# A change to a kernel

A Trainium2 kernel in raw Bass. Each change is traced through the code before it is run; then its result is given, and at the end why.

## The inputs

From the reference program:

~~~python
kernel_name = 'mk_decoder_postln_d4_seqx_r4_945b3a'
~~~

The reference program's inputs, by name, type and shape:

~~~text
x: float32 [16, 128, 256]
ctx_1024: float32 [16, 128, 256]
L0_attn_qkv_w: float32 [256, 768]
L0_attn_qkv_b: float32 [768]
L0_attn_out_w: float32 [256, 256]
L0_attn_out_b: float32 [256]
L0_attn_proj: float32 [16, 16, 64]
L0_xattn_Wq: float32 [256, 256]
L0_xattn_Wk: float32 [256, 256]
L0_xattn_Wv: float32 [256, 256]
L0_ffn_ln1_w: float32 [256]
L0_ffn_ln1_b: float32 [256]
L0_ffn_in_proj_w: float32 [768, 256]
L0_ffn_in_proj_b: float32 [768]
L0_ffn_out_proj_w: float32 [256, 256]
L0_ffn_out_proj_b: float32 [256]
L0_ffn_ln2_w: float32 [256]
L0_ffn_ln2_b: float32 [256]
L0_ffn_router_w: float32 [8, 256]
L0_ffn_w1: float32 [8, 256, 512]
L0_ffn_w2: float32 [8, 512, 256]
L1_attn_norm_w: float32 [256]
L1_attn_Wq: float32 [256, 256]
L1_attn_Wk: float32 [256, 128]
L1_attn_Wv: float32 [256, 128]
L1_attn_Wo: float32 [256, 256]
L1_attn_gate: float32 []
L1_attn_log_temperature: float32 []
L1_xattn_w: float32 [1, 1, 256]
L1_xattn_u: float32 [1, 1, 256]
L1_ffn_wr: float32 [256]
L1_ffn_br: float32 []
L1_ffn_W1: float32 [8, 256, 1024]
L1_ffn_b1: float32 [8, 1024]
L1_ffn_W2: float32 [8, 1024, 256]
L1_ffn_b2: float32 [8, 256]
L2_attn_qkv_w: float32 [256, 768]
L2_attn_c1: float32 []
L2_attn_c2: float32 []
L2_attn_conv1_w: float32 [4, 1, 3]
L2_attn_gn_g: float32 [4]
L2_attn_gn_b: float32 [4]
L2_attn_conv2_w: float32 [1, 4, 3]
L2_attn_conv2_b: float32 [1]
L2_attn_ch_w1: float32 [256, 64]
L2_attn_ch_b1: float32 [64]
L2_attn_ch_w2: float32 [64, 256]
L2_attn_ch_b2: float32 [256]
L2_attn_proj_w: float32 [256, 256]
L2_attn_proj_b: float32 [256]
L2_xattn_Wq: float32 [256, 256]
L2_xattn_bq: float32 [256]
L2_xattn_Wk: float32 [256, 256]
L2_xattn_bk: float32 [256]
L2_xattn_Wv: float32 [256, 256]
L2_xattn_bv: float32 [256]
L2_xattn_Wo: float32 [256, 256]
L2_xattn_bo: float32 [256]
L2_ffn_router_w: float32 [8, 256]
L2_ffn_router_bias: float32 [8]
L2_ffn_sw1: float32 [256, 512]
L2_ffn_sw3: float32 [256, 512]
L2_ffn_sw2: float32 [512, 256]
L2_ffn_ew1: float32 [8, 256, 256]
L2_ffn_ew2: float32 [8, 256, 256]
L3_attn_in_proj_w: float32 [1024, 256]
L3_attn_conv_w: float32 [512, 1, 4]
L3_attn_conv_b: float32 [512]
L3_attn_x_proj_w: float32 [544, 512]
L3_attn_dt_proj_w: float32 [512, 512]
L3_attn_dt_proj_b: float32 [512]
L3_attn_A_log: float32 [512, 16]
L3_attn_D: float32 [512]
L3_attn_out_proj_w: float32 [256, 512]
L3_ffn_k0: bool [512, 1024]
L3_ffn_k1: bool [1024, 1024]
L3_ffn_k2: bool [1024, 256]
L3_ffn_s0: float32 []
L3_ffn_s1: float32 []
L3_ffn_s2: float32 []
~~~

## The kernel

This version passes the check below. Parts that the changes do not touch are left out, as marked.

~~~python
from contextlib import ExitStack
import concourse.bass as bass
from concourse import mybir
F32 = mybir.dt.float32
BF16 = mybir.dt.bfloat16
F32R = mybir.dt.float32r
I32 = mybir.dt.int32
U8 = mybir.dt.uint8
ALU = mybir.AluOpType
ACT = mybir.ActivationFunctionType
AX_X = mybir.AxisListType.X
P = 128
# ... lines 13 to 22 left out
EXPERTS = 8
# ... lines 24 to 68 left out
        self.before = sb("earlier_expert", [P, EXPERTS * EXPERTS])
# ... lines 70 to 326 left out
                    mm = pe.transpose(self.ctx[:, seq(t)], self.contextT[(k - 1) % 2][:, t, :], net.ident[:])
                mm.then_inc(self.sums_ready, 1)
            if k < SEQUENCES:
                pe.wait_ge(self.shift_ready, k + 1)
                if k >= 1:
                    pe.wait_ge(self.copy_ready, k)
                self.wait_taken(pe, done - 1)
                self.sixteen_heads(pe, self.shifted, self.kT[g % 2], self.qT[g % 2], b,
                                   net.mates_k, net.mates_q).then_inc(self.shifted_ready, 1)
    def run_act(self, act, take, rest=None):
        nc = self.net.nc
        def do(name):
            if self.by_act(name):
                act.wait_ge(self.filled, self.number[name] + 1)
                take(self.bank(name), *name).then_inc(self.taken_act, 1)
        for name in self.first:
            do(name)
        for k in range(self.STEPS):
            if 1 <= k <= SEQUENCES:
                act.wait_ge(self.contextT_ready, k)
                if k >= 3:
                    act.wait_ge(self.sums_ready, k - 2)
                nc.scalar.copy(self.contextT[(k - 1) % 2][:].rearrange("p t q -> p (t q)"),
                               self.ctxT).then_inc(self.copy_ready, 1)
            for name in self.pieces(k):
                do(name)
            if rest:
                rest(k)
            if k < SEQUENCES:
                act.wait_ge(self.shifted_ready, k + 1)
                if k >= 2:
                    act.wait_ge(self.contextT_ready, k - 1)
                nc.scalar.activation(self.probs[k % 2][:].rearrange("p r t q -> p r (t q)"), self.shifted,
                                     ACT.Exp, scale=self.scale).then_inc(self.exp_ready, 1)
    def run_dve(self, dve, chain, take, rest, between=None):
        net, nc = self.net, self.net.nc
        def do(name):
            if not self.by_act(name):
                dve.wait_ge(self.filled, self.number[name] + 1)
                take(self.bank(name), *name).then_inc(self.taken_dve, 1)
        for name in self.first:
            do(name)
        dve.wait_ge(self.ones_ready, 2)
        for k in range(self.STEPS):
            g, b = divmod(k, NB)
            if k < SEQUENCES:
                dve.wait_ge(self.scores_ready, k + 1)
                slots = net.negmax[k % 2][:, 0:NH * SLOT].rearrange("p (h s) -> p h s", s=SLOT)
                nc.vector.reduce_max(slots[:, :, SHIFT_ROW].rearrange("p (t r) -> p r t", t=4),
                                     self.scores.rearrange("p r (t k) -> p r t k", t=4), AX_X,
                                     negate=True).then_inc(self.negmax_ready, 1)
            for name in self.pieces(k):
                do(name)
            if between:
                between(k)
            if k < SEQUENCES:
                dve.wait_ge(self.negmaxT_ready, k + 1)
                q = self.qT[g % 2][:, :, seq(b)]
                nc.vector.tensor_tensor(q, q, self.maxT.rearrange("p (t q) -> p t q", t=4),
                                        ALU.add).then_inc(self.shift_ready, 1)
            if 1 <= k <= SEQUENCES:
                n = k - 1
                dve.wait_ge(self.sums_ready, n + 1)
                got = self.ctx.rearrange("p (h s) -> p h s", s=SLOT)
                chain(nc.vector.reciprocal(self.rec[n % 2][:], got[:, :, DH]))
                self.free_context(dve, n)
                nc.vector.tensor_tensor(self.context[:, n % NB, :].rearrange("p (h d) -> p h d", h=NH),
                                        got[:, :, 0:DH], self.rec[n % 2][:].unsqueeze(2).broadcast_to([P, NH, DH]),
                                        ALU.mult).then_inc(self.context_ready, 1)
            rest(k)
    def free_context(self, dve, n):
        pass
def project_beside(k):
    g, b = divmod(k, NB)
    first = [("v", 0, 0), ("v", 0, 1)] if k == 0 else []
    if g + 1 >= GROUPS:
        return first
    return first + [(kind, g + 1, i) for kind, i in ((("k", 0), ("k", 1)), (("q", 0),), (("q", 1),),
                                                     (("v", 0), ("v", 1)))[b]]
FIRST_PIECES = [(kind, 0, u) for kind in "kq" for u in range(2)]
# ... lines 407 to 413 stand in the diff
def route_beside(k):
    return ([("logits", g, 0) for g in routed_in(k, "logits")] + [("keys", g, 0) for g in routed_in(k, "shift")]
            + [("count", g, 0) for g in routed_in(k, "place")])
def logits_pe(pe, out, xT, router):
    for f in range(FT):
        mm = pe.matmul(out[0:EXPERTS, :], router[:, f, :], xT[:, f, :], start=f == 0, stop=f == FT - 1)
    return mm
def turn_logits_pe(pe, net, out, rows):
    for b in range(NB):
        mm = pe.transpose(out[:, b * EXPERTS:(b + 1) * EXPERTS], rows[0:EXPERTS, seq(b)],
                          net.ident[0:EXPERTS, 0:EXPERTS])
    return mm
def output_beside(k):
    g, b = divmod(k, NB)
    kind, of = (("x", g - 2), ("c", g - 1), ("y", g - 1), ("", -1))[b]
    return [(kind, of, i) for i in range(2)] if 0 <= of < GROUPS else []
PAD = P + 2
FIRST_UNITS = 4
class Wkv:
    UNITS, PIECES = GROUPS * FT, 4
    def __init__(self, net, sb):
        self.net = net
        self.decay, self.bonus = sb("decay", [P, FT]), sb("bonus", [P, FT])
        self.decays = sb("decays", [P, FT, NB * PAD])
        self.ek, self.ekv = sb("exp_k", [P, NB, PAD]), sb("exp_k_v", [P, NB, PAD])
        self.scans = sb("scans", [P, 4, NB, PAD])
        self.out = sb("quotient", [P, T])
    def begin(self, signals, first, end):
        self.consts_ready, self.zeros_ready, self.ek_ready, self.ekv_ready, self.scanned, self.used, self.out_ready = signals
        self.units = range(first, end)
        self.each = len(self.units) * self.PIECES // SEQUENCES
    def by_seq(self, ap):
        return ap.rearrange("p (b t) -> p b t", b=NB)
    def from_step(self, k):
        if not self.each:
            return []
        return [n for n in self.units
                if k == (((n - self.units[0]) * self.PIECES - 2) // self.each + 1 if n > self.units[0] else 0)]
    def run_sp(self, sp, n):
        g, f = divmod(n, FT)
        sp.wait_ge(self.out_ready, n - self.units[0] + 1)
        sp.dma_start(self.net.wkv[g][:, f * T:(f + 1) * T], self.out[:]).then_inc(self.net.wkv_stored, 16)
    def consts_act(self, w):
        nc = self.net.nc
        nc.scalar.activation(self.decay[:], w["w"], ACT.Exp).then_inc(self.consts_ready, 1)
        nc.scalar.activation(self.bonus[:], w["u"], ACT.Exp).then_inc(self.consts_ready, 1)
    def room(self, engine, n):
        if n > self.units[0]:
            engine.wait_ge(self.used, n - self.units[0])
        elif n == 0:
            engine.wait_ge(self.zeros_ready, 2)
    def exp_act(self, act, k):
        for n in self.from_step(k):
            g, f = divmod(n, FT)
            self.room(act, n)
            self.net.nc.scalar.activation(self.ek[:, :, 1:P + 1], self.by_seq(self.net.ctxT_all[:, g, f, :]),
                                          ACT.Exp).then_inc(self.ek_ready, 1)
    def zeros_pool(self):
        for buf in (self.ek, self.ekv):
            self.net.nc.gpsimd.memset(buf[:], 0.0).then_inc(self.zeros_ready, 1)
    def product_pool(self, pool, k):
        for n in self.from_step(k):
            g, f = divmod(n, FT)
            pool.wait_ge(self.ek_ready, n - self.units[0] + 1)
            self.room(pool, n)
            self.net.nc.gpsimd.tensor_tensor(self.ekv[:, :, 1:P + 1], self.ek[:, :, 1:P + 1],
                                             self.by_seq(self.net.ctxT_all[:, g, f, :]),
                                             ALU.mult).then_inc(self.ekv_ready, 1)
    def consts_dve(self, dve, chain, w):
        dve.wait_ge(self.consts_ready, 2)
        for f in range(FT):
            chain(self.net.nc.vector.tensor_scalar(self.decays[:, f, :], w["inside"], self.decay[:, f:f + 1],
                                                   None, ALU.mult))
    def scan(self, n, src, k, back):
        data = src[:].rearrange("p b t -> p (b t)")
        mult = self.decays[:, n % FT, :]
        dst = self.scans[:, k, :, :].rearrange("p b t -> p (b t)")
        if back:
            data, mult, dst = data[:, ::-1], mult[:, ::-1], dst[:, ::-1]
        self.net.nc.vector.tensor_tensor_scan(dst, mult, data, 0.0, ALU.mult, ALU.add).then_inc(self.scanned, 1)
# ... lines 494 to 904 left out
def l0_ffn_attention(net, prefetch):
# ... lines 906 to 908 left out
    with ExitStack() as sub:
# ... lines 910 to 914 left out
        route = net.routing
# ... lines 916 to 929 left out
        before, after = Norms(net, sb, "h", h_root), Norms(net, sb, "x", rstd_ready)
        cT = tiles(net.r[:].rearrange("p b d -> p (b d)"), FT)
        normed = net.normed_all
        last = NB * (GROUPS - 1)
        with nc.Block() as block:
# ... lines 935 to 940 left out
            def _(pe):
# ... lines 942 to 946 left out
                def work(out, kind, g, i):
                    xT = net.xT_all[:, g, :, :]
                    if kind in "hx":
                        pe.wait_ge(h_ready if kind == "h" else x_ready, NB * (g + 1))
                        return turn(out, normed[:, NB * g:NB * (g + 1), :], g, i)
# ... lines 952 to 960 left out
                    if kind == "logits":
# ... lines 962 to 965 left out
                    if kind == "keys":
                        heads.wait_taken(pe, heads.number["logits", g, 0])
                        return turn_logits_pe(pe, net, out, key_rows)
                    if kind == "count":
                        return route.count_pe(pe, out, of_group(g))
# ... lines 971 to 978 left out
            def _(act):
# ... lines 980 to 991 left out
                def rest(k):
                    for g in routed_in(k - 1, "shift"):
# ... lines 994 to 997 left out
            def _(dve):
                chain = Chain(dve, dve_steps)
                def take(src, kind, g, i):
# ... lines 1001 to 1005 left out
                    if kind == "y":
                        x1 = normed[:, NB * g + 2 * i:NB * g + 2 * i + 2, :]
# ... lines 1008 to 1011 left out
                    if kind == "logits":
# ... lines 1013 to 1015 left out
                    if kind == "count":
                        return route.take_dve(src, of_group(g))
# ... lines 1018 to 1020 left out
                def shift(g):
                    heads.wait_taken(dve, heads.number["keys", g, 0])
                    chain(nc.vector.reduce_max(mx[:, of_group(g)], prob[:], AX_X))
                    nc.vector.tensor_tensor(prob[:], prob[:], mx[:, of_group(g)].unsqueeze(2).broadcast_to(
                        [P, NB, EXPERTS]), ALU.subtract).then_inc(shifted_ready, 1)
                def choose(g):
                    of, tt = of_group(g), nc.vector.tensor_tensor
                    dve.wait_ge(weighed, g + 1)
                    chain(nc.vector.reduce_sum(total[:, of], prob[:], AX_X))
                    chain(nc.vector.reciprocal(total[:, of], total[:, of]))
                    chain(tt(prob[:], prob[:], total[:, of].unsqueeze(2).broadcast_to([P, NB, EXPERTS]), ALU.mult))
                    ranks_dve(net, chain, prob[:], greater[:], equal[:])
                def mark(g):
                    of, tt = of_group(g), nc.vector.tensor_tensor
                    mark_dve(net, chain, chosen[:], greater[:], equal[:], ranks[:])
                    chain(tt(route.gates[:, of, :], prob[:], chosen[:], ALU.mult))
                    chain(nc.vector.tensor_copy(route.mask[:, of, :], chosen[:]))
                    route.sofar_dve(chain, of)
                def place(g):
                    heads.wait_taken(dve, heads.number["count", g, 0])
                    route.slots_dve(chain, of_group(g))
                    if g == GROUPS - 1:
                        route.table_dve(chain)
                        nc.vector.engine_nop().then_inc(table_ready, 1)
                def first_norm(g):
                    dve.wait_ge(net.x_back[0][g], 16 * NB)
                    for n in range(NB * g, NB * (g + 1)):
                        before.take(chain, n, net.x_all[:, n, :])
                    before.root(chain, g)
                def rest(k):
                    g, b = divmod(k, NB)
                    if b == 0 and g + 2 < GROUPS:
                        first_norm(g + 2)
                    for of in routed_in(k, "shift"):
                        shift(of)
                    if b == 2 and 1 <= g <= GROUPS:
                        dve.wait_ge(heads.taken_dve, heads.dve_upto[heads.number["y", g - 1, 1]])
                        nc.vector.engine_nop().then_inc(x1_ready, 1)
                        for n in range(NB * (g - 1), NB * g):
                            after.take(chain, n, normed[:, n, :])
                        after.root(chain, g - 1)
                    if b == 2 and g == GROUPS:
                        dve.wait_ge(base_ready, GROUPS)
                        dve.wait_ge(x_ready, last)
                        for n in range(last, SEQUENCES):
                            after.normalise(nc.vector, dve.wait_ge, n, normed[:, n, :], normed[:, n, :], x_ready)
                    for kind, do in (("place", place), ("choose", choose), ("mark", mark),
                                     ("weigh", lambda of: route.weights_dve(chain, of_group(of)))):
                        for of in routed_in(k, kind):
                            do(of)
                route.clear_dve(chain)
                dve.wait_ge(net.ready["l0_ffn_attention"], 16)
                for g in range(2):
                    first_norm(g)
                    for n in range(NB * g, NB * (g + 1)):
                        before.normalise(nc.vector, dve.wait_ge, n, normed[:, n, :], net.x_all[:, n, :], h_ready)
                heads.run_dve(dve, chain, take, rest)
            @block.gpsimd
            def _(pool):
                tt = nc.gpsimd.tensor_tensor
                def with_bias(g):
                    heads.wait_taken(pool, heads.number["h", g, 1])
                    pool.wait_ge(net.x_back[0][g], 16 * NB)
                    of = slice(NB * g, NB * (g + 1))
                    tt(normed[:, of, :], net.x_all[:, of, :], w["bo"].unsqueeze(1).broadcast_to([P, NB, D]),
                       ALU.add).then_inc(xb_ready, 1)
                def base(g):
                    pool.wait_ge(x1_ready, g + 1)
                    of = slice(NB * g, NB * (g + 1))
                    tt(net.x_all[:, of, :], net.x_all[:, of, :], normed[:, of, :], ALU.add).then_inc(base_ready, 1)
                heads.run_pool()
                pool.wait_ge(net.ready["l0_ffn_attention"], 16)
                with_bias(0)
                with_bias(1)
                for n in range(2 * NB, 3 * NB):
                    before.normalise(nc.gpsimd, pool.wait_ge, n, normed[:, n, :], net.x_all[:, n, :], h_ready)
                with_bias(2)
                for n in range(last, SEQUENCES):
                    before.normalise(nc.gpsimd, pool.wait_ge, n, normed[:, n, :], net.x_all[:, n, :], h_ready)
                for g in range(2, GROUPS):
                    base(g - 2)
                    pool.wait_ge(base_ready, g - 1)
                    for n in range(NB * (g - 2), NB * (g - 1)):
                        after.normalise(nc.gpsimd, pool.wait_ge, n, normed[:, n, :], normed[:, n, :], x_ready)
                    if g == 2:
                        with_bias(GROUPS - 1)
                route.scatter_pool(pool, normed, of_group(0))
                base(GROUPS - 2)
# ... lines 1109 to 1116 stand in the diff
    net.end_sublayer()
def ranks_dve(net, chain, key, greater, equal):
    nc, n = net.nc, key.shape[1]
    shape = [P, n, EXPERTS, EXPERTS]
    other = key.unsqueeze(2).broadcast_to(shape)
    own = key.unsqueeze(3).broadcast_to(shape)
    chain.step(nc.vector.tensor_tensor(greater, other, own, ALU.is_gt))
    chain(nc.vector.tensor_tensor(equal, other, own, ALU.is_equal))
    chain(nc.vector.tensor_tensor(equal.rearrange("p b e o -> p b (e o)"),
                                  equal.rearrange("p b e o -> p b (e o)"),
                                  net.before[:].unsqueeze(1).broadcast_to([P, n, EXPERTS * EXPERTS]),
                                  ALU.mult))
def mark_dve(net, chain, chosen, greater, equal, rank):
    nc = net.nc
    chain(nc.vector.tensor_tensor(greater, greater, equal, ALU.add))
    chain(nc.vector.reduce_sum(rank, greater, AX_X))
    chain(nc.vector.tensor_scalar(chosen, rank, 2.0, None, ALU.is_lt))
def floor_dve(nc, chain, out, src, whole, above):
    chain(nc.vector.tensor_copy(whole, src))
    chain(nc.vector.tensor_tensor(above, whole, src, ALU.is_gt))
    chain(nc.vector.tensor_tensor(out, whole, above, ALU.subtract))
class Routing:
    def __init__(self, net, sb, name, top_k):
        self.net, self.top_k, self.cols = net, top_k, EXPERT_COLS[name]
        self.tiles, self.tile = TILE_COUNTS[name], TILE_ROWS[name]
        wide = [P, SEQUENCES, EXPERTS]
        self.mask = sb("chosen_mask", wide, BF16)
        self.sofar = sb("chosen_so_far", [P, GROUPS + 1, EXPERTS], BF16)
        self.of_round = sb("chosen_in_round", [P, EXPERTS])
        self.rank, self.gates, self.picked = (sb(n, wide) for n in ("slots", "gates", "picked"))
        self.slot = [sb(f"slot{k}", [P, SEQUENCES]) for k in range(top_k)]
        self.slot_no = [sb(f"slot_number{k}", [P, SEQUENCES], I32) for k in range(top_k)]
        self.weight = [sb(f"slot_gate{k}", [P, SEQUENCES]) for k in range(top_k)]
        self.counts, self.need, self.upto, self.part = (sb(n, [P, EXPERTS]) for n in (
            "counts", "tiles_needed", "tiles_up_to", "part"))
        self.whole = sb("whole_tiles", [P, EXPERTS], I32)
        table_room = net.ctx_room[1][:].rearrange("p b d -> p (b d)")[:, NB * D - 320:].bitcast(BF16)
        self.past = [table_room[:, i * 320:i * 320 + self.tiles * EXPERTS].rearrange("p (t e) -> p t e", t=self.tiles)
                     for i in range(2)]
        self.expert, self.first, self.row = (sb(n, [P, self.tiles]) for n in ("tile_expert", "tile_first", "tile_row"))
        self.table = sb("tile_table", [P, 2, self.tiles], I32)
        self.scattered = net.scattered
        self.rows_moved = net.rows_moved
        net.rows_moved += top_k
    def begin(self, signals):
        self.mask_ready, self.slots_ready = signals
        self.rounds = {}
    def round(self, of):
        return self.rounds.setdefault((of.start, of.stop), len(self.rounds) + 1)
    def clear_dve(self, chain):
        chain(self.net.nc.vector.memset(self.sofar[:, 0, :], 0.0))
    def sofar_dve(self, chain, of):
        nc, r = self.net.nc, self.round(of)
        nc.vector.engine_nop().then_inc(self.mask_ready, 1)
        if of.stop < SEQUENCES:
            chain(nc.vector.reduce_sum(self.of_round[:], self.mask[:, of, :].rearrange("p b e -> p e b"), AX_X))
            chain(nc.vector.tensor_tensor(self.sofar[:, r, :], self.sofar[:, r - 1, :], self.of_round[:], ALU.add))
    def count_pe(self, pe, bank, of):
        pe.wait_ge(self.mask_ready, self.round(of))
        m, ones, r = of.stop - of.start, self.net.ones[:], self.round(of)
        end = m + (of.stop == SEQUENCES)
        def from_tile(ap, first):
            return (bank[:, first * EXPERTS:end * EXPERTS].rearrange("p (b e) -> p b e", e=EXPERTS),
                    ap.unsqueeze(1).broadcast_to([P, end - first, EXPERTS]))
        out, before = from_tile(self.sofar[:, r - 1, :], 0)
        pe.matmul(out, ones, before, start=True, stop=False)
        for n in range(end - 1):
            out, chosen = from_tile(self.mask[:, of.start + n, :], n + 1)
            pe.matmul(out, ones, chosen, start=False, stop=False)
        return pe.matmul(bank[:, 0:m * EXPERTS], self.net.earlier[:],
                         self.mask[:, of, :].rearrange("p b e -> p (b e)"), start=False, stop=True)
    def take_dve(self, bank, of):
        nc, m = self.net.nc, of.stop - of.start
        ins = nc.vector.tensor_tensor(self.rank[:, of, :],
                                      bank[:, 0:m * EXPERTS].rearrange("p (b e) -> p b e", b=m),
                                      self.net.slot0[:].unsqueeze(1).broadcast_to([P, m, EXPERTS]), ALU.add)
        if of.stop == SEQUENCES:
            ins = nc.vector.tensor_copy(self.counts[:], bank[:, m * EXPERTS:(m + 1) * EXPERTS])
        return ins
    def slots_dve(self, chain, of):
# ... lines 1197 to 1243 left out
    def scatter_pool(self, pool, source, of):
        net, nc = self.net, self.net.nc
        if self.round(of) == 1:
            pool.wait_ge(net.slots_zeroed, 16 * (EXPERTS + 1))
        pool.wait_ge(self.slots_ready, self.round(of))
        for n in range(of.start, of.stop):
            for k in range(self.top_k):
                nc.gpsimd.indirect_dma_start(
                    net.slots_dram, bass.IndirectOffsetOnAxis(ap=self.slot_no[k][:, n:n + 1], axis=0),
                    source[:, n, :], None).then_inc(self.scattered, 16)
# ... lines 1254 to 1517 left out
        homes, route = Homes(net), net.routing
# ... lines 1519 to 1545 left out
class Turns:
# ... lines 1547 to 1549 left out
    def __init__(self, net, sb, rstd_ready):
# ... lines 1551 to 1554 left out
        self.var, self.rstd, self.room, self.shift = (sb("turn_" + n, [P, rounds, 4 * NB])
                                                      for n in ("var", "rstd", "room", "shift"))
# ... lines 1557 to 1565 left out
    def roots(self, chain, i):
# ... lines 1567 to 1581 left out
        chain(nc.vector.scalar_tensor_tensor(out=self.shift[:, r, of], in0=mean[:, of], scalar=-1.0,
# ... lines 1583 to 1591 left out
    def bias(self, i, kind, b):
        return self.shift[:, self.ORDER.index(i), kind.start + b:kind.start + b + 1]
def l1_attn(net, prefetch):
# ... lines 1595 to 1597 left out
    with ExitStack() as sub:
# ... lines 1599 to 1622 left out
        route = net.routing
# ... lines 1624 to 1626 left out
        ROUNDS, COUNT = [of_group(g) for g in range(GROUPS)], 7
# ... lines 1628 to 1633 left out
        with nc.Block() as block:
# ... lines 1635 to 1645 left out
            def _(pe):
# ... lines 1647 to 1676 left out
                def four(u, lhs_tile, rhs_tile, mask, done, shift):
# ... lines 1678 to 1680 left out
                    for a in range(4):
                        b, i = 2 * u + a // 2, a % 2
                        if shift:
# ... lines 1684 to 1858 left out
            def _(dve):
# ... lines 1860 to 1935 left out
                def choose(i):
# ... lines 1937 to 1948 left out
                def place(i):
# ... lines 1950 to 1959 left out
                for g in range(GROUPS):
# ... lines 1961 to 1971 left out
                    if g == GROUPS - 1:
                        dve.wait_ge(net.ready["l1_ffn"], 16)
                        keys_of(0)
                        choose(0)
                    divide(g)
                second(GROUPS - 2)
                place(0)
# ... lines 1979 to 1981 left out
                choose(1)
                second(GROUPS - 1)
                place(1)
                turns.roots(chain, GROUPS + 1)
                keys_of(2)
                choose(2)
                keys_of(3)
                place(2)
                choose(3)
                place(3)
# ... lines 1992 to 1994 left out
            def _(pool):
# ... lines 1996 to 2001 left out
                for of in ROUNDS:
                    pool.wait_ge(x2_ready, of.stop)
                    route.scatter_pool(pool, net.x_all, of)
# ... lines 2005 to 2448 left out
def l2_ffn(net, prefetch):
# ... lines 2450 to 2452 left out
    with ExitStack() as sub:
# ... lines 2454 to 2457 left out
        route = Routing(net, sb, "l2_ffn", 2)
# ... lines 2459 to 2467 left out
        logits = net.banks[0][:, 0:SEQUENCES * EXPERTS].rearrange("p (b e) -> p b e", b=SEQUENCES)
# ... lines 2469 to 2475 left out
        with nc.Block() as block:
# ... lines 2477 to 2523 left out
            def _(act):
# ... lines 2525 to 2528 left out
                nc.scalar.activation(s[:], logits, ACT.Sigmoid).then_inc(sigmoid_ready, 1)
# ... lines 2530 to 2593 left out
            def _(pool):
                route.scatter_pool(pool, net.x_all, every)
# ... lines 2596 to 2701 left out
        def gate_by_z(engine, wait, g, m, sums=DT_):
# ... lines 2703 to 3478 left out
def decoder(nc, x, ctx, out, params, cols, consts):
    with ExitStack() as cx:
# ... lines 3481 to 3634 left out
        with ExitStack() as early:
# ... lines 3636 to 3644 left out
            with ExitStack() as first:
                net.normed_all = first.enter_context(nc.sbuf_tensor("normed", [P, SEQUENCES, D], F32))
# ... lines 3647 to 3680 left out
def strangers(token):
    import numpy as np
    block, place = token // SEQUENCES, token % SEQUENCES
    of_q = [place < j for j in range(1, SEQUENCES)]
    of_k = [place >= j for j in range(1, SEQUENCES)]
# ... lines 3686 to 3798 left out
        "before": np.tile(np.tril(np.ones((EXPERTS, EXPERTS), np.float32), -1).reshape(1, -1), (P, 1)),
# ... lines 3800 to 3809 left out
~~~

## The check

Each version is built for the chip and then run in the instruction-level simulator with its race detector on. The run must end, and the outputs must be finite and agree with the reference within bounds. A version can fail by a data race, a semaphore race, a deadlock, NaN or inf, wrong values, a read of memory that it has not written, or a refusal by the build. The simulator fills memory that was never written with NaN and refuses most reads of bytes that still belong to an earlier tile.

## Change 1, to the kernel above

~~~diff
--- before.py
+++ after.py
@@ -407,7 +407,7 @@
 ROUTED_STEPS = NB * (GROUPS + 1) + 5
 def of_group(g):
     return slice(NB * g, NB * (g + 1))
-ROUTE = {"logits": (9, 13, 17, 21), "shift": (10, 14, 18, 22), "choose": (11, 15, 19, 23), "mark": (12, 16, 20, 23), "place": (13, 17, 21, 24),
+ROUTE = {"logits": (9, 13, 16, 21), "shift": (10, 14, 16, 22), "choose": (11, 15, 17, 23), "mark": (12, 16, 17, 23), "place": (13, 17, 18, 24),
          "weigh": (15, 24, 24, 24)}
 def routed_in(k, kind):
     return [g for g in range(GROUPS) if ROUTE[kind][g] == k]
@@ -1109,8 +1109,8 @@
                 pool.wait_ge(base_ready, GROUPS - 1)
                 for n in range(NB * (GROUPS - 2), last):
                     after.normalise(nc.gpsimd, pool.wait_ge, n, normed[:, n, :], normed[:, n, :], x_ready)
+                route.scatter_pool(pool, normed, of_group(1))
                 base(GROUPS - 1)
-                route.scatter_pool(pool, normed, of_group(1))
                 pool.wait_ge(x_ready, SEQUENCES)
                 for g in range(2, GROUPS):
                     route.scatter_pool(pool, normed, of_group(g))
~~~

### Trace

1. Hunk 1 alters `ROUTE` for group 2: logits 17 to 16, shift 18 to 16, choose 19 to 17, mark 20 to 17, place 21 to 18. It touches the shared `prob`, `greater`, `equal`, `chosen`, `ranks`, the pieces logits/keys/count, and `shifted_ready`, `weighed`, `mask_ready`, `slots_ready`. Hunk 2 puts `route.scatter_pool(pool, normed, of_group(1))` before `base(GROUPS - 1)` on the gpsimd queue, touching `normed`, `slots_ready`, `base_ready`.

2. Ranges: `of_group(g)` is `slice(NB * g, NB * (g + 1))`; the printed constants fit NB = 4, GROUPS = 4, SEQUENCES = 16, so `ROUTED_STEPS` is 25. The last entries, at 24, stay inside it.

3. Old lifetimes of `prob`, which has no group index. Group 0: shift 10, choose 11, mark 12. Group 1: 14, 15, 16. Group 2: 18, 19, 20. Group 3: 22, 23, 23. No two overlap; `mark` is the last reader, through `tt(route.gates[:, of, :], prob[:], chosen[:], ALU.mult)`.

4. New lifetimes. Group 1 keeps shift 14, choose 15, mark 16; group 2 has shift 16, choose 17, mark 17. Step 16 holds both `shift(2)` and `mark(1)`. Which comes first? In vector's `rest(k)`, `for of in routed_in(k, "shift"): shift(of)` stands above the loop over place, choose, mark, weigh. So `shift(2)` is issued before `mark(1)`.

5. What does `shift(2)` do to `prob`? It waits for the keys piece of group 2 to be taken, reduces `prob` to a maximum, and subtracts it in place. So by then `prob` holds group 2's keys, and group 1's normalised probabilities from `choose(1)` at step 15 are gone. `mark(1)` then uses group 1's `greater` and `equal`, still intact, but multiplies `chosen` by group 2's shifted keys into `route.gates` for group 1. That is finite and wrong on every schedule that reaches it.

6. Does anything else touch `prob` beside `mark(1)`? The subtract ends in `.then_inc(shifted_ready, 1)`. Scalar's `rest(k)` handles `routed_in(k - 1, "shift")`, so at k = 17 it serves group 2. Its body is left out, but `choose` waits `weighed` at g + 1 and sums `prob` directly, so an exponential written back to `prob` lies between the two semaphores. It needs `shifted_ready` = 3, which the instruction ahead of `mark(1)` supplies. `mark(1)` must still run an add, a reduce and a compare before its read of `prob`.

7. Could another wait hold scalar until `mark(1)` has read? At k = 17, `1 <= k <= SEQUENCES` is false, so no context copy. Pieces at 17 are ("c", 3) and count of group 1. The c pieces depend on `context_ready`, which vector increments before `rest(16)`. Count waits `mask_ready`, set inside `mark(1)`, but vector takes it. Only if count were filled before a c piece that scalar takes would scalar be ordered after `mark(1)`.

8. The piece concatenation is left out. However, step 16 now holds both ("x", 2) and logits of group 2, and logits need the x turned into `xT_all` first. A workable order at 16 therefore has output pieces ahead of route pieces; the same order at 17 puts c ahead of count and leaves scalar unordered. Engines synchronise only through semaphores, as the Trainium skill states in its architecture page, so the scalar write and the vector read collide.

9. Group 2 at step 17: `place(1)`, `choose(2)`, `mark(2)` run in that order, and the unindexed rank buffers are written by `choose(2)` after `mark(1)` at 16. Group 3 starts shift at 22, long after. These close.

10. Hunk 2: can the earlier scatter block? It needs `slots_ready` for round 2, from `place(1)` at step 17. Vector first waits on `base_ready` at GROUPS at step 18 (b == 2, g == 4), and `base(3)` comes after the scatter. 17 precedes 18, so no cycle. `normed` of group 1 is written by normalise before its x pieces, logits and slots, so the `slots_ready` wait covers that read.

11. Weighing: the second hunk holds. The first overlaps two groups in one `prob`. The wrong gates are certain; the concurrent scalar write against the read in `mark(1)` is likely to be reported during the run, before outputs are compared. Forecast: failure by a data race on `prob`, with wrong values as the alternative if the unseen piece order happens to hold scalar back.

Verdict before the run: it fails with a data race (chance of passing: 4 in 100).

### Result

The version failed with a data race.

~~~text
RaceCondition: Single-core race (core 0)
READ(l0_ffn_attention0_prob) without proper synchronization with prior op WRITE(l0_ffn_attention0_prob) which is Activation instruction #245, but this READ is only synchronized with Activation instructions through #243.
Prior Instruction I-5893 : ACT Activation wait:S[signal22]>=3 out=[dt.float32@l0_ffn_attention0_prob_set:[[32, 128], [1, 32]]] in=[dt.float32@l0_ffn_attention0_prob_set:[[32, 128], [1, 32]], 0, 1, 0] func=ActivationFunctionType.Exp  update:S[signal23]++1
Current Instruction I-6432 : DVE TensorTensor wait:S[signal21]>=181 out=[dt.float32@l0_ffn_experts_route_gates_set+32:[[128, 128], [1, 32]]] in=[dt.float32@l0_ffn_attention0_prob_set:[[32, 128], [1, 32]], dt.float32@l0_ffn_attention0_chosen_set:[[32, 128], [1, 32]]] op=AluOpType.mult  update:S[signal21]++1
~~~

## Trying a fix

Step 6 found this fault. ACT I-5893 is group 2's `Exp`, released at `signal22` >= 3; DVE I-6432 is the `prob` by `chosen` product for gates at +32, group 1. Group 1's mark must precede `shift(2)`, so its entry moves from 16 to 15.

~~~diff
--- before.py
+++ after.py
@@ -408,5 +408,5 @@
 def of_group(g):
     return slice(NB * g, NB * (g + 1))
-ROUTE = {"logits": (9, 13, 16, 21), "shift": (10, 14, 16, 22), "choose": (11, 15, 17, 23), "mark": (12, 16, 17, 23), "place": (13, 17, 18, 24),
+ROUTE = {"logits": (9, 13, 16, 21), "shift": (10, 14, 16, 22), "choose": (11, 15, 17, 23), "mark": (12, 15, 17, 23), "place": (13, 17, 18, 24),
          "weigh": (15, 24, 24, 24)}
 def routed_in(k, kind):
~~~

At step 15 the loop issues `choose(1)`, then `mark(1)`, as group 3 does at 23. The chained product reads `prob` before step 16 admits group 2's keys and shift. Every group 2 entry and the earlier scatter stay. `mask_ready` keeps its count and only comes earlier. The risks are `weigh` of group 0, now issued after `mark(1)`, whose body is left out, and a hidden fault in place or count at 17 and 18; both look small. Chance of passing: 85 in 100.

The patched version passed the check.

The run confirms that the schedule with `mark(1)` at step 15 passes; the patched version was not run on a chip. The patch cures the fault and keeps both hunks. It gives up the old order of `mark(1)` after `weigh` of group 0; the try's view that this is harmless rested on a left-out body. Later steps for group 2's `shift`, `choose`, `mark` and `place` could also mend it, but would take back part of the change. No run tested hunk 2 alone.

## Why change 1 failed

`prob` has no group index, so the last read of one group must be ordered before the next group's keys and shift enter it. The rule comes from the single buffer; the shared step 16 breaks it, since the keys piece of group 2 is taken into `prob` before `rest(16)`, and the `shift` loop there stands above the loop over the other kinds. In the passing kernel, `mark(1)` at 16 preceded `shift(2)` at 18.

A chip would be harmed: even without the race, `prob` already holds group 2's keys, so group 1's gates are wrong; engines synchronise only through semaphores, by the Trainium skill's architecture page.

The trace in hindsight. The forecast was right, and steps 4 to 6 decided it. The order given in step 9 holds. Steps 6 to 8 rested on left-out lines: the scalar body, and the order of pieces, where step 8 guessed output before route. The message settles the Exp in place on `prob` and that no wait orders the read after it. The alternative of wrong values, named in step 11, belongs to the same overlap, and the patched version lacks it. Step 10's moved scatter remains in the patched version, which passed the check.

To carry over. When a step table of a software pipeline is retimed, check for each buffer without a group index that the last reader of one group is ordered before the next group's first writer, including the order of kinds inside a shared step. Where the two are on different engines, the order of issue is not enough: a semaphore wait must order the write after the read.
